# A change to a kernel

A Trainium2 kernel in raw Bass. Each change is traced through the code before it is run; then its result is given, and at the end why.

## The inputs

The reference program's inputs, by name, type and shape:

~~~text
x: float32 [64, 64, 256]
ctx_1024: float32 [64, 64, 128]
g_xattn: float32 [1]
g_ffn: float32 [1]
L0_xattn_Wq: float32 [256, 256]
L0_xattn_bq: float32 [256]
L0_xattn_Wk: float32 [128, 256]
L0_xattn_bk: float32 [256]
L0_xattn_Wv: float32 [128, 256]
L0_xattn_bv: float32 [256]
L0_xattn_Wkv_dca: float32 [128, 512]
L0_xattn_bkv_dca: float32 [512]
L0_xattn_qn_w: float32 [16]
L0_xattn_qn_b: float32 [16]
L0_xattn_kn_w: float32 [16]
L0_xattn_kn_b: float32 [16]
L0_xattn_kn_dca_w: float32 [16]
L0_xattn_kn_dca_b: float32 [16]
L0_xattn_Wo: float32 [256, 256]
L0_xattn_bo: float32 [256]
L0_ffn_gate_weight: float32 [8, 256]
L0_ffn_w_gate: float32 [8, 176, 256]
L0_ffn_w_up: float32 [8, 176, 256]
L0_ffn_w_down: float32 [8, 256, 176]
L0_ffn_sw_gate: float32 [352, 256]
L0_ffn_sw_up: float32 [352, 256]
L0_ffn_sw_down: float32 [256, 352]
~~~

## The kernel

This version passes the check below. Parts that the changes do not touch are left out, as marked.

~~~python
from contextlib import ExitStack
import concourse.bass as bass
from concourse import mybir
ALU = mybir.AluOpType
ACT = mybir.ActivationFunctionType
AX = mybir.AxisListType
F32 = mybir.dt.float32
F32R = mybir.dt.float32r
I32 = mybir.dt.int32
P = 128
def gated_cross_attention_and_moe(nc, a, out):
    T, D = a["x"].shape
    W = D + 2
    NS = 64
    NQ = T // NS
    NM, ND = 48, 16
    NK = NM + ND
    HD = 16
    H = D // HD
    NT = T // P
    DC = D // P
    G = P // 32
    SCALE = float(HD) ** -0.5
    RSQRT_SEED = 0x5F3759DF
    E = a["gateT"].shape[1]
    EBITS = (E - 1).bit_length()
    F = 176
    FS = 2 * F
    NE = (2 * T + E * (P - 1)) // P
    NE += -NE % 4
    CUTS = {"sh": [(k, min(k + P, FS)) for k in range(0, FS, P)], "ex": [(k, min(k + P, F)) for k in range(0, F, P)]}
    with ExitStack() as ctx:
        def sb(name, shape, dt=F32):
            return ctx.enter_context(nc.sbuf_tensor(name, shape, dt))
        def pb(name, shape, dt=F32):
            return ctx.enter_context(nc.psum_tensor(name, shape, dt))
        def sem(name):
            return ctx.enter_context(nc.semaphore(name))
        ident = sb("ident", [P, P])
        proj = [sb(f"proj_{n}", [P, 8, D], F32R) for n in "hl"]
        WQ, WKM, WVM, WKD, WVD, WO = 0, 2, 3, 4, 5, 6
# ... lines 42 to 56 left out
        WALL = a["w_all"].shape[1]
        PIECE = 384
        NPIECE = WALL // PIECE
# ... lines 60 to 67 left out
        yTs = [sb(f"yT_{n}", [P, 2, 2, 2, NK], F32R) for n in "hl"]
        xTs = [sb(f"xT_{n}", [P, 2, DC, P], F32R) for n in "hl"]
        hTs = [sb(f"hT_{n}", [P, 2, 3, P], F32R) for n in "hl"]
        idx = sb("idx", [P, 4, 2], mybir.dt.uint32)
        dest = sb("dest", [P, 4, 1], mybir.dt.uint32)
        c15 = sb("c15", [P, 2 * H])
        pad_row = sb("pad_row", [P, W])
        X = sb("X", [P, NT, D])
        st1 = sb("st1", [P, NT, 6])
        mv1 = sb("mv1", [P, NT, 2])
        rstd1 = sb("rstd1", [P, NT])
        rstd2 = sb("rstd2", [P, NT])
        st2 = sb("st2", [P, 2, 6])
        mvr = sb("mvr", [P, 2, 2])
        mv2 = sb("mv2", [P, NT, 2])
        ARENA = 10 * 1024 + 512
        arena = sb("arena", [P, ARENA])
        used = [0]
        def take(*shape, dt=F32):
            n = 1
            for d in shape:
                n *= d
            at, used[0] = used[0], used[0] + n
            assert used[0] <= ARENA
            ap = arena[:, at:at + n]
            if dt != F32:
                ap = ap.bitcast(dt)
            names = "abcde"[:len(shape)]
            return ap.rearrange("p (" + " ".join(names) + ") -> p " + " ".join(names),
                                **dict(zip(names, shape))) if len(shape) > 1 else ap
        y_in = take(2, P)
# ... lines 99 to 101 left out
        var = take(2, 2 * H)
        hv = take(2, 2 * H)
        seed = take(2, 2 * H, dt=I32)
# ... lines 105 to 110 left out
        S = take(2, G, 4, NK)
# ... lines 112 to 114 left out
        PT = take(G, DC, P)
        early = PT.rearrange("p g c n -> p (g c n)")
        xm = take(2, D)
# ... lines 118 to 166 left out
        p_c = pCO[:, 0:256].rearrange("p (c n) -> p c n", c=DC)
# ... lines 168 to 173 left out
        s_yz, s_yh = sem("y_zeros"), sem("y_high")
# ... lines 175 to 191 left out
        s_yl = [sem(f"y_loaded{n}") for n in range(2)]
# ... lines 193 to 200 left out
        s_xn, s_tx, s_xh, s_xl = sem("xn_ready"), sem("xnT_in_psum"), sem("xnT_high"), sem("xnT_rest")
        s_pqk, s_raw, s_proj, s_sq, s_vev = sem("qk_projected"), sem("qk_copied"), sem("v_projected"), sem("squared"), sem("v_ready")
        s_vr, s_seed, s_var = sem("var_summed"), sem("seed_shifted"), sem("seed_ready")
        s_nw, s_rs = sem("newton_step"), sem("rstd_ready")
        s_qk, s_tq, s_qe = sem("qk_normed"), sem("qkT_in_psum"), sem("qkT_ready")
        s_sc, s_max, s_mx = sem("scores_ready"), sem("max_ready"), sem("max_subtracted")
        s_ex, s_sum, s_rd = sem("exp_ready"), sem("sums_ready"), sem("reciprocal_ready")
        s_nm, s_pt, s_pe = sem("probs_ready"), sem("probsT_in_psum"), sem("probsT_ready")
        s_pv, s_ch, s_cl, s_wo = sem("ctxT_in_psum"), sem("ctxT_high"), sem("ctxT_rest"), sem("attn_out")
        s_res, s_b2, s_l2 = sem("residual_added"), sem("ln2_bn"), sem("ln2_stats")
        s_out = sem("out_written")
        s_passed = {nc.gpsimd: sem("pool_passed"), nc.tensor: sem("pe_passed"), nc.scalar: sem("act_passed")}
        block = ctx.enter_context(nc.Block())
        def ge(eng, s, value):
            if not isinstance(value, int) or value > 0:
                eng.wait_ge(s, value)
        def settle(eng):
            eng.sem_inc(s_passed[eng], 1)
        def over_tiles(eng, step, n=NT, unroll=2, low=0, ahead=2):
            first = 4
            rounds = (n - ahead - first) // unroll
            for i in range(low, first):
                step(i, i % unroll)
            with eng.Fori(first // unroll, first // unroll + rounds) as r:
                for b in range(unroll):
                    step(r * unroll + b, b)
            for i in range(first + rounds * unroll, n + 2):
                step(i, i % unroll)
        def over_attention(eng, step):
            over_tiles(eng, step, NT, 4, -3, 4)
        def passes(t, b, each, ring=4):
            return (t // ring) * each if isinstance(t, int) else (t - b) * (each // ring)
        def at_tile(ap, t, width=1):
            return ap[:, t * width:(t + 1) * width] if isinstance(t, int) else ap[:, bass.ds(t * width, width)]
        def real(t, n=NT):
            return not isinstance(t, int) or 0 <= t < n
        def heads(ap):
            return ap.rearrange("p (h d) -> p h d", d=HD)
        xs = nc.dram_tensor("rows_by_expert", [NE * P, W], F32, kind="Internal").ap()
        ys = nc.dram_tensor("outputs_by_token", [2 * T + 4 * P, D], F32, kind="Internal").ap()
        def row_tile(dram, t):
            return dram[t * P:(t + 1) * P] if isinstance(t, int) else dram[bass.ts(t, P)]
        bank = [pS[:, 0, :], pS[:, 1, :], pS[:, 2, :], pS[:, 3, :], pQK[:], pV[:],
                pT[:].rearrange("p a c n -> p (a c n)"), pCO[:]]
        def gate_up(k, b):
            if k == "sh":
                return bank[2 * b][:, 0:FS], bank[2 * b + 1][:, 0:FS]
            return bank[2 * b][:, 0:F], bank[2 * b][:, F:2 * F]
        p_xT, p_hT, p_y = bank[4], bank[5], bank[6]
        def ffn_pe(pe, k, n):
# ... lines 251 to 256 left out
            def load_expert(t, tb):
                if tb == 0:
                    r = t // 4
                    pe.reg_load(four, te[0:1, r:r + 1] if isinstance(t, int) else te[0:1, bass.ds(r, 1)])
                pe.reg_alu(regs[tb], four, EBITS * tb, ALU.logical_shift_right)
                pe.reg_alu(regs[tb], regs[tb], (1 << EBITS) - 1, ALU.bitwise_and)
            def products(dst, pairs):
                last = len(pairs) - 1
                for m, ((xh, xl), (wh, wl)) in enumerate(pairs):
                    pe.matmul(dst, xh, wl, start=(m == 0), stop=False)
                    pe.matmul(dst, xl, wh, start=False, stop=False)
                    r = pe.matmul(dst, xh, wh, start=False, stop=(m == last))
                return r
            def step(i, b):
                b2, o = b % 2, 1 - b % 2
                def transpose_x(t, tb):
                    if k == "sh":
                        pe.wait_ge(s["x"], t + 1)
                        src = x2[:, tb, :]
                    else:
                        pe.wait_ge(s_xs[tb], passes(t, tb, 16) + 16)
                        src = rows_in[:, tb, :]
                    ge(pe, s["xl"], t)
                    for c in range(DC):
                        m = pe.transpose(p_xT[:, c * P:(c + 1) * P], src[:, c * P:(c + 1) * P], ident[:])
                    m.then_inc(s["xt"], 1)
                if isinstance(i, int) and i == 0:
                    transpose_x(0, 0)
                    if k == "ex":
                        load_expert(0, 0)
                if real(i + 1, n):
                    transpose_x(i + 1, (b + 1) % 4)
                if real(i - 1, n):
                    pe.wait_ge(s["h"], i)
                    ge(pe, s["hl"], i - 1)
                    for m, (k0, k1) in enumerate(cuts):
                        r = pe.transpose(p_hT[0:k1 - k0, m * P:(m + 1) * P], hid[:, o, k0:k1], ident[:])
                    r.then_inc(s["ht"], 1)
                if real(i, n):
                    pe.wait_ge(s["xl"], i + 1)
                    ge(pe, s["h"], i - 1)
                    x = [(xTs[0][:, b2, c, :], xTs[1][:, b2, c, :]) for c in range(DC)]
                    if k == "sh":
                        for m, dst in enumerate(gate_up(k, b2)):
                            r = products(dst, [(x[c], [w[:, c, m * FS:(m + 1) * FS] for w in sgu]) for c in range(DC)])
                    else:
                        e = pe.snap(regs[b], min_val=0, max_val=E - 1)
                        cols = bass.ds(e * (2 * F), 2 * F)
                        r = products(bank[2 * b2][:, 0:2 * F], [(x[c], [w[:, c, cols] for w in gu]) for c in range(DC)])
                    r.then_inc(s["gu"], 1)
                if k == "ex" and real(i + 1, n):
                    load_expert(i + 1, (b + 1) % 4)
                if real(i - 2, n):
                    t = i - 2
                    pe.wait_ge(s["hl"], t + 1)
                    ge(pe, s["yd"], t)
                    h = [(hTs[0][0:k1 - k0, b2, m, :], hTs[1][0:k1 - k0, b2, m, :]) for m, (k0, k1) in enumerate(cuts)]
                    if k == "sh":
                        w = [[w[0:k1 - k0, m, :] for w in sdn] for m, (k0, k1) in enumerate(cuts)]
                    else:
                        e = pe.snap(regs[(b - 2) % 4], min_val=0, max_val=E - 1)
                        w = [[w[0:k1 - k0, m, bass.ds(e * D, D)] for w in dn] for m, (k0, k1) in enumerate(cuts)]
                    products(p_y[:, 0:D], list(zip(h, w))).then_inc(s["y"], 1)
# ... lines 320 to 322 left out
            def high_x(t, b):
                act.wait_ge(s["xt"], t + 1)
                ge(act, s["gu"], t - 1)
                act.activation(xTs[0][:, b].rearrange("p c n -> p (c n)"), p_xT[:, 0:D], ACT.Copy).then_inc(s["xh"], 1)
            def step(i, b):
                e, o = b % 2, 1 - b % 2
                if isinstance(i, int) and i == 0:
                    high_x(0, 0)
                if real(i + 1, n):
                    high_x(i + 1, o)
                if real(i - 1, n):
                    act.wait_ge(s["ht"], i)
                    ge(act, s["y"], i - 2)
                    for m, (k0, k1) in enumerate(cuts):
                        r = act.activation(hTs[0][0:k1 - k0, o, m, :], p_hT[0:k1 - k0, m * P:(m + 1) * P], ACT.Copy)
                    r.then_inc(s["hh"], 1)
                if real(i, n):
                    act.wait_ge(s["gu"], i + 1)
                    ge(act, s["h"], i - 1)
                    act.activation(sg[:, e, 0:cuts[-1][1]], gate_up(k, e)[0], ACT.Silu).then_inc(s["silu"], 1)
                if k == "ex" and real(i - 2, n):
                    act.wait_ge(s["y"], i - 1)
                    r = (b - 2) % 4
                    ge(act, s_ys[r], passes(i - 2, r, 16))
                    act.activation(y_sb[:, r, :], p_y[:, 0:D], ACT.Copy).then_inc(s["yd"], 1)
            over_tiles(act, step, n, 4)
        def ffn_dve(dve, k, n, make_x):
            s, cuts = ffn[k], CUTS[k]
            def rest_x(t, b):
                dve.wait_ge(s["xh"], t + 1)
                ge(dve, s["gu"], t - 1)
                dve.tensor_tensor(xTs[1][:, b].rearrange("p c n -> p (c n)"), p_xT[:, 0:D],
                                  xTs[0][:, b].rearrange("p c n -> p (c n)").bitcast(F32), ALU.subtract).then_inc(s["xl"], 1)
            def step(i, b):
                e, o = b % 2, 1 - b % 2
                if isinstance(i, int) and i == 0:
                    if make_x:
                        for t in range(3):
                            make_x(t, t)
                    rest_x(0, 0)
                if real(i + 1, n):
                    rest_x(i + 1, o)
                if real(i - 1, n):
                    dve.wait_ge(s["hh"], i)
                    ge(dve, s["y"], i - 2)
                    for m, (k0, k1) in enumerate(cuts):
                        r = dve.tensor_tensor(hTs[1][0:k1 - k0, o, m, :], p_hT[0:k1 - k0, m * P:(m + 1) * P],
                                              hTs[0][0:k1 - k0, o, m, :].bitcast(F32), ALU.subtract)
                    r.then_inc(s["hl"], 1)
                if real(i, n):
                    dve.wait_ge(s["silu"], i + 1)
                    ge(dve, s["ht"], i - 1)
                    w = cuts[-1][1]
                    dve.tensor_tensor(hid[:, e, 0:w], sg[:, e, 0:w], gate_up(k, e)[1], ALU.mult).then_inc(s["h"], 1)
                if make_x and real(i + 3, n):
                    make_x(i + 3, (b + 3) % 4)
                if k == "ex" and real(i, n):
                    dve.wait_ge(s_xs[b], passes(i, b, 16) + 16)
                    dve.tensor_scalar(rank_off[:, b:b + 1], rows_in[:, b, D + 1:W], at_tile(te_f, i), float(T),
                                      ALU.not_equal, ALU.mult).then_inc(s_second, 1)
                    dve.tensor_scalar(pad_off[:, b:b + 1], rows_in[:, b, D + 1:W], -1.0, float(P * b),
                                      ALU.is_equal, ALU.mult).then_inc(s_second, 1)
                    dve.wait_ge(s_second, 2 * i + 2)
                    ge(dve, s_ys[b], passes(i, b, 16))
                    dve.scalar_tensor_tensor(out=dest[:, b, :], in0=rank_off[:, b:b + 1], scalar=rows_in[:, b, D:D + 1],
                                             in1=pad_off[:, b:b + 1], op0=ALU.add, op1=ALU.add).then_inc(s_dest, 1)
                if k == "sh" and real(i - 2, n):
                    t = i - 2
                    dve.wait_ge(s["y"], i - 1)
                    dve.scalar_tensor_tensor(out=X[:, t, :], in0=p_y[:, 0:D], scalar=tg[:, 1:2], in1=X[:, t, :],
                                             op0=ALU.mult, op1=ALU.add).then_inc(s["yd"], 1)
            over_tiles(dve, step, n, 4, ahead=3)
        def route(dve):
            count = [0]
            def done(ins):
                count[0] += 1
                ins.then_inc(s_rs_, 1)
                dve.wait_ge(s_rs_, count[0])
            def over_e(v):
                return v.unsqueeze(2).broadcast_to([P, NT, E])
            def over_t(v):
                return v.unsqueeze(1).broadcast_to([P, NT, E])
# ... lines 405 to 407 left out
            done(dve.tensor_reduce(r1, p_lg, AX.X, ALU.max))
            dve.tensor_tensor(lg, p_lg, over_e(r1), ALU.subtract).then_inc(s_rx, 1)
            dve.wait_ge(s_re, 1)
            done(dve.tensor_reduce(r1, lg, AX.X, ALU.add))
# ... lines 412 to 414 left out
            for w, oh, e in ((w1, oh1, e1), (w2, oh2, r2)):
# ... lines 416 to 420 left out
                if w is w1:
                    done(dve.scalar_tensor_tensor(out=lg, in0=oh, scalar=-2.0, in1=lg, op0=ALU.mult, op1=ALU.add))
            dve.tensor_tensor(both, oh1, oh2, ALU.add).then_inc(s_oh, 1)
            done(dve.tensor_tensor(wsum, w1, w2, ALU.add))
            done(dve.tensor_scalar(wsum, wsum, 1e-20, None, ALU.add))
# ... lines 426 to 468 left out
        N_W, N_K = 9 * 16, 7 * 16
        Q = NT // 4
        @block.sync
        def _(sp):
            def load_y(t, b):
                if real(t):
                    ge(sp, s_y, t - 1)
                    src = a["ctxT"][:, bass.ts(t, P)] if not isinstance(t, int) else a["ctxT"][:, t * P:(t + 1) * P]
                    sp.dma_start(y_in[:, b, :], src).then_inc(s_yl[b], 16)
            for dst, src in (
                (w_in[:, WQ:WQ + DC], a["wq"].rearrange("(c p) n -> p c n", p=P)),
# ... lines 480 to 484 left out
            ):
                sp.dma_start(dst, src).then_inc(s_w, 16)
            for n in range(4):
                sp.dma_start(X[:, n * Q:(n + 1) * Q, :],
# ... lines 489 to 492 left out
                (gateT[:], a["gateT"].rearrange("(c p) n -> p c n", p=P)), (tri[:], a["tri"]), (ones[:], a["ones"]),
                (pad_row[:, D:W], a["pad"]), (e_idx[:], a["e_idx"]), (j_idx[:], a["j_idx"]), (tok_idx[:], a["tok_idx"]),
            ):
                sp.dma_start(dst, src).then_inc(s_k, 16)
            def attention_io(i, b):
                load_y(i + 4, b % 2)
                if real(i, NPIECE):
                    ge(sp, s_split, i - 1)
                    sp.dma_start(stage[:, b % 2, :], at_tile(a["w_all"], i, PIECE)).then_inc(s_ws[b % 2], 16)
                if isinstance(i, int) and i == 2:
                    sp.wait_ge(s_zero, 2)
                    sp.wait_ge(s_k, N_K)
                    zeros = pad_row[:].unsqueeze(1).broadcast_to([P, NE, W])
                    sp.dma_start(xs.rearrange("(t p) d -> p t d", p=P), zeros).then_inc(s_zf, 16)
            over_attention(sp, attention_io)
            def load_rows(j, b):
                if real(j, NE):
                    ge(sp, ffn["ex"]["xt"], j - 3)
                    ge(sp, s_dest, j - 3)
                    sp.dma_start(rows_in[:, b, :], row_tile(xs, j)).then_inc(s_xs[b], 16)
            def expert_io(i, b):
                load_rows(i + 3, (b + 3) % 4)
            for done in s_sc1:
                sp.wait_ge(done, NT // 4 * 32)
            for j in range(3):
                load_rows(j, j)
            over_tiles(sp, expert_io, NE, 4, ahead=3)
            def load_outputs(t, b):
                if real(t):
                    ge(sp, s_os[b], passes(t, b, 16))
                    both_ranks = ys[0:2 * T, :].rearrange("(r t) d -> t r d", r=2)
                    sp.dma_start(g[:, b], row_tile(both_ranks, t)).then_inc(s_g[b], 16)
            def store_out(t, b):
                if real(t):
                    sp.wait_ge(s_cmb, t + 1)
                    sp.dma_start(row_tile(out, t), g[:, b, 1, :]).then_inc(s_os[b], 16)
            def combine_io(i, b):
                load_outputs(i + 2, (b + 2) % 4)
                store_out(i, b)
            for done in s_ys:
                sp.wait_ge(done, NE // 4 * 16)
            for t in range(2):
                load_outputs(t, t)
            over_tiles(sp, combine_io, unroll=4)
            for n in range(4):
                sp.wait_ge(s_os[n], NT // 4 * 16)
        @block.gpsimd
        def _(pool):
# ... lines 541 to 543 left out
                               pattern=[[-1, P]], channel_multiplier=1).then_inc(s_id, 1)
            pool.memset(pad_row[:, 0:D], 0.0)
            pool.memset(c15[:], 1.5)
            pool.memset(vbd[:], 0.0).then_inc(s_zero, 1)
            pool.memset(yTs[0][:].bitcast(F32), 0.0).then_inc(s_yz, 1)
            pool.memset(yTs[1][:].bitcast(F32), 0.0).then_inc(s_yz, 1)
            pool.memset(rows_r[:].bitcast(F32), 0.0).then_inc(s_zero, 1)
            pool.wait_ge(s_yz, 2)
            def spread_y(t, b):
                ge(pool, s_yl[b], (t - b) * 8 + 16 if not isinstance(t, int) else (t // 2 + 1) * 16)
                ge(pool, s_proj, t - 1)
                settle(pool)
                yi = y_in[:, b, :].rearrange("p (s k) -> p s k", s=2)
                for n, (k0, k1) in enumerate(((0, NM), (NM, NK))):
                    m = pool.tensor_copy(yTs[0][:, b, n, :, k0:k1], yi[:, :, k0:k1])
                m.then_inc(s_yh, 1)
                pool.wait_ge(s_yh, t + 1)
                for n, (k0, k1) in enumerate(((0, NM), (NM, NK))):
                    m = pool.tensor_tensor(yTs[1][:, b, n, :, k0:k1], yi[:, :, k0:k1],
                                           yTs[0][:, b, n, :, k0:k1].bitcast(F32), ALU.subtract)
                m.then_inc(s_y, 1)
            def newton(t, b):
                pool.wait_ge(s_var, t + 1)
                y0 = seed[:, b, :].bitcast(F32)
                chain = t * 12
                for n in range(3):
# ... lines 570 to 573 left out
                    pool.wait_ge(s_nw, chain + 4 * n + 1)
                    pool.tensor_tensor(yt[:, b, :], yt[:, b, :], hv[:, b, :], ALU.mult).then_inc(s_nw, 1)
                    pool.wait_ge(s_nw, chain + 4 * n + 2)
                    pool.tensor_tensor(yt[:, b, :], yt[:, b, :], c15[:], ALU.add).then_inc(s_nw, 1)
                    pool.wait_ge(s_nw, chain + 4 * n + 3)
                    if n == 0:
# ... lines 580 to 583 left out
            def normalise(t, b):
                pool.wait_ge(s_rd, t + 1)
                for n, (k0, k1) in enumerate(((0, NM), (NM, NK))):
                    p = S[:, b, :, :, k0:k1].rearrange("p g c k -> p (g c) k")
                    r = den[:, b, n, :].unsqueeze(2).broadcast_to([P, H, k1 - k0])
                    pool.tensor_tensor(p, p, r, ALU.mult).then_inc(s_nm, 1)
            def step(i, b):
                even, odd = b % 2, (b + 1) % 2
                if real(i + 3):
                    spread_y(i + 3, odd)
                if real(i + 2):
                    newton(i + 2, even)
                if real(i):
                    normalise(i, even)
                if real(i, NPIECE):
                    pool.wait_ge(s_high, i + 1)
                    settle(pool)
                    pool.tensor_tensor(at_tile(w_all[1], i, PIECE), stage[:, even, :],
                                       at_tile(w_all[0], i, PIECE).bitcast(F32), ALU.subtract).then_inc(s_split, 1)
            over_attention(pool, step)
            pool.wait_ge(s_zf, 16)
            pool.wait_ge(s_pos, 1)
            def places(i, b):
                for n, pos in enumerate((pos1, pos2)):
                    m = pool.tensor_copy(idx[:, b, n:n + 1], pos[:, i:i + 1] if isinstance(i, int) else pos[:, bass.ds(i, 1)])
                m.then_inc(s_idx, 1)
                return [bass.IndirectOffsetOnAxis(ap=idx[:, b, n:n + 1], axis=0) for n in range(2)]
            def scatter(i, b):
                if real(i):
                    ge(pool, s_sc1[b], passes(i, b, 32))
                    settle(pool)
                    to = places(i, b)
                    pool.wait_ge(s_idx, i + 1)
                    pool.wait_ge(ffn["sh"]["x"], i + 1)
                    settle(pool)
                    for n in range(2):
                        pool.indirect_dma_start(xs, to[n], x2_row[:, b, :], None).then_inc(s_sc1[b], 16)
            over_tiles(pool, scatter, unroll=4)
            def scatter_back(i, b):
                if real(i, NE):
                    pool.wait_ge(s_dest, i + 1)
                    pool.wait_ge(ffn["ex"]["yd"], i + 1)
                    settle(pool)
                    to = bass.IndirectOffsetOnAxis(ap=dest[:, b, 0:1], axis=0)
                    pool.indirect_dma_start(ys, to, y_sb[:, b, :], None).then_inc(s_ys[b], 16)
            over_tiles(pool, scatter_back, NE, 4)
        @block.scalar
        def _(act):
            act.wait_ge(s_w, N_W)
            act.activation(masks_r[:], row_masks, ACT.Copy)
            act.wait_ge(s_cen, 1)
            act.wait_ge(s_zero, 2)
            act.activation(rows_r[0:4, :], rows, ACT.Copy).then_inc(s_rh, 1)
            for n in range(2):
                act.activation(proj[0][:, 4 * n:4 * n + 4], w_in[:, 4 * n:4 * n + 4], ACT.Copy).then_inc(s_wh, 1)
            act.wait_ge(s_st, 1)
            act.activation(rstd1[:, 0:Q], rstd1[:, 0:Q], ACT.Sqrt).then_inc(s_rt, 1)
            def step(i, b):
                even, odd = b % 2, (b + 1) % 2
                if real(i + 2):
                    t = i + 2
                    act.wait_ge(s_pqk, t + 1)
                    ge(act, s_vr, t)
                    act.activation(sq, pQK[:], ACT.Square).then_inc(s_sq, 1)
                    ge(act, s_tq, t - 1)
                    act.activation(qk[:, even, :], pQK[:], ACT.Copy).then_inc(s_raw, 1)
                if real(i):
                    act.wait_ge(s_mx, 2 * (i + 1))
                    act.activation(S[:, even], S[:, even], ACT.Exp, scale=SCALE).then_inc(s_ex, 1)
                if real(i - 1):
                    t = i - 1
                    act.wait_ge(s_pt, t + 1)
                    ge(act, s_pv, t)
                    act.activation(PT.rearrange("p g c n -> p g (c n)"), p_pt, ACT.Copy).then_inc(s_pe, 1)
                if real(i + 1):
                    t = i + 1
                    act.wait_ge(s_tq, t + 1)
                    ge(act, s_sc, t - 1)
                    act.activation(qT[:, odd].rearrange("p c n -> p (c n)"), pT[:, 0].rearrange("p c n -> p (c n)"),
                                   ACT.Identity, scale=vecs[:, 0:1], bias=vecs[:, 1:2])
                    for par in range(2):
                        for n, (k0, k1) in enumerate(((0, NM), (NM, NK))):
                            m = act.activation(
                                kT[:, odd, :, par, :, k0:k1],
                                pT[:, 1].rearrange("p c (s k) -> p c s k", s=2)[:, :, :, k0:k1],
                                ACT.Identity, scale=kvec[:, par, 2 * n:2 * n + 1], bias=kvec[:, par, 2 * n + 1:2 * n + 2])
                    m.then_inc(s_qe, 1)
                if real(i - 1):
                    t = i - 1
                    act.wait_ge(s_pv, t + 1)
                    ge(act, s_wo, t - 1)
                    act.activation(hTs[0][:, odd, 0:DC], p_c, ACT.Copy).then_inc(s_ch, 1)
                if real(i, NPIECE):
                    n = (i - even) * 8 + 16 if not isinstance(i, int) else (i // 2 + 1) * 16
                    act.wait_ge(s_ws[even], n)
                    settle(act)
                    act.activation(at_tile(w_all[0], i, PIECE), stage[:, even, :], ACT.Copy).then_inc(s_high, 1)
                if real(i + 3):
                    t = i + 3
                    act.wait_ge(s_tx, t + 1)
                    ge(act, s_pqk, t - 1)
                    act.activation(xTs[0][:, odd].rearrange("p c n -> p (c n)"), p_x, ACT.Copy).then_inc(s_xh, 1)
                if real(i + 2):
                    t = i + 2
                    act.wait_ge(s_proj, t + 1)
                    ge(act, s_pv, t - 3)
                    pairs = p_v.rearrange("p (j h d) -> p j h d", h=2, d=HD)
                    for s in range(2):
                        for par in range(2):
                            m = act.activation(vbd[64 * par:64 * par + 64, (b + 2) % 4, s, :, par, :],
                                               pairs[64 * s:64 * s + 64, :, par, :], ACT.Copy)
                    m.then_inc(s_vev, 1)
            def attention(i, b):
                step(i, b)
                if isinstance(i, int) and i == -1:
                    act.wait_ge(s_st, 2)
                    act.activation(rstd1[:, Q:NT], rstd1[:, Q:NT], ACT.Sqrt).then_inc(s_rt, 1)
                    act.activation(tg[:], gates[:], ACT.Tanh).then_inc(s_tg, 1)
            over_attention(act, attention)
            act.wait_ge(s_v2, 1)
            act.activation(rstd2[:], rstd2[:], ACT.Sqrt).then_inc(s_rt2, 1)
            def evac_x2T(i, b):
                if real(i):
                    act.wait_ge(s_t2, i + 1)
                    ge(act, s_lg, i - 3)
                    act.activation(x2T[:, b].rearrange("p c n -> p (c n)"), bank[b][:, 0:D], ACT.Copy).then_inc(s_e2, 1)
            over_tiles(act, evac_x2T, unroll=4)
            act.wait_ge(s_rx, 1)
# ... lines 712 to 715 left out
        def _(pe):
            def parts(dst, pairs, bias=None):
                for m, ((xh, xl), (wh, wl)) in enumerate(pairs):
                    pe.matmul(dst, xh, wl, start=(m == 0), stop=False)
                    pe.matmul(dst, xl, wh, start=False, stop=False)
                    pe.matmul(dst, xh, wh, start=False, stop=False)
                return pe.matmul(dst, masks_r[:], rows_r[:, bias * D:(bias + 1) * D], start=False, stop=True)
            def project(t, b):
                pe.wait_ge(s_xl, t + 1)
                pe.wait_ge(s_y, t + 1)
                ge(pe, s_raw, t)
                w = lambda n: [p[:, n, :] for p in proj]
                x = [[p[:, b, c, :] for p in xTs] for c in range(DC)]
                y = [[p[:, b, n].rearrange("p s k -> p (s k)") for p in yTs] for n in range(2)]
                parts(pQK[:, 0:D], [(x[c], w(WQ + c)) for c in range(DC)], 0)
                parts(pQK[:, D:2 * D], [(y[0], w(WKM)), (y[1], w(WKD))], 1).then_inc(s_pqk, 1)
            def project_v(t, b):
                ge(pe, s_vev, t)
                y = [[p[:, b, n].rearrange("p s k -> p (s k)") for p in yTs] for n in range(2)]
                parts(p_v, [(y[n], [p[:, w, :] for p in proj]) for n, w in enumerate((WVM, WVD))], 2).then_inc(s_proj, 1)
            def step(i, b):
                even, odd = b % 2, (b + 1) % 2
                if real(i):
                    pe.wait_ge(s_qe, i + 1)
                    ge(pe, s_mx, 2 * i)
                    ge(pe, s_pe, i - 1)
                    for c in range(DC):
                        for s in range(2):
                            for g in range(G):
                                m = pe.matmul(p_sc[64 * s:64 * s + 64, g, c * P:(c + 1) * P],
                                              qT[32 * g:32 * g + 32, even, c, 64 * s:64 * s + 64],
                                              kT[32 * g:32 * g + 32, even, c, :, s, :], start=True, stop=True)
                    m.then_inc(s_sc, 1)
                if real(i + 2):
                    project(i + 2, even)
                if real(i - 2):
                    t = i - 2
                    pe.wait_ge(s_cl, t + 1)
                    parts(p_o, [([h[:, even, c] for h in hTs], [p[:, WO + c, :] for p in proj]) for c in range(DC)],
                          3).then_inc(s_wo, 1)
                if real(i - 1):
                    t = i - 1
                    pe.wait_ge(s_nm, 2 * (t + 1))
                    if real(i):
                        pe.wait_ge(s_mx, 2 * (i + 1))
                    for g in range(G):
                        for c in range(DC):
                            m = pe.transpose(p_pt[:, g, c * P:(c + 1) * P],
                                             S[:, odd, g, 2 * c:2 * c + 2, :].rearrange("p h k -> p (h k)"), ident[:])
                    m.then_inc(s_pt, 1)
                if real(i + 1):
                    t = i + 1
                    pe.wait_ge(s_qk, t + 1)
                    if real(i + 2):
                        pe.wait_ge(s_xl, i + 3)
                    for n in range(2):
                        for c in range(DC):
                            m = pe.transpose(pT[:, n, c, :], qk[:, odd, n * D + c * P:n * D + (c + 1) * P], ident[:])
                    m.then_inc(s_tq, 1)
                if real(i - 1):
                    t = i - 1
                    pe.wait_ge(s_pe, t + 1)
                    ge(pe, s_res, t)
                    for s in range(2):
                        for c in range(DC):
                            for g in range(G):
                                m = pe.matmul(p_c[32 * g:32 * g + 32, c, 64 * s:64 * s + 64],
                                              vbd[:, (b - 1) % 4, s, G * c + g].rearrange("p h d -> p (h d)"),
                                              PT[:, g, c, 64 * s:64 * s + 64], start=True, stop=True)
                    m.then_inc(s_pv, 1)
                if real(i + 2):
                    project_v(i + 2, even)
                if real(i + 3):
                    t = i + 3
                    pe.wait_ge(s_xn, t + 1)
                    ge(pe, s_qe, t - 1)
                    for c in range(DC):
                        m = pe.transpose(p_x[:, c * P:(c + 1) * P], xn[:, odd, c * P:(c + 1) * P], ident[:])
                    m.then_inc(s_tx, 1)
# ... lines 795 to 821 left out
        def _(dve):
# ... lines 823 to 825 left out
            for w, s in cases:
                dve.tensor_reduce(s, heads(w), AX.X, ALU.add).then_inc(s_c, 1)
            dve.wait_ge(s_c, 5)
            dve.tensor_scalar(csum[:, 0:4], csum[:, 0:4], 1.0 / HD, None, ALU.mult).then_inc(s_c, 1)
            dve.tensor_scalar(bsum[:], bsum[:], 1.0 / HD, None, ALU.mult).then_inc(s_c, 1)
            dve.wait_ge(s_c, 7)
            for w, s in cases:
# ... lines 833 to 837 left out
            def ln1_stats(n):
                dve.wait_ge(s_x[n], 16)
                for t in range(n * Q, (n + 1) * Q):
                    m = dve.bn_stats(st1[:, t, :], X[:, t, :])
                m.then_inc(s_bn, 1)
                dve.wait_ge(s_bn, n + 1)
                for t in range(n * Q, (n + 1) * Q):
                    m = dve.bn_aggr(mv1[:, t, :], st1[:, t, :])
                m.then_inc(s_mv, 1)
            def ln1_var(k0, k1):
                dve.tensor_scalar(rstd1[:, k0:k1], mv1[:, k0:k1, 1], 1e-5, None, ALU.add).then_inc(s_st, 1)
            ln1_stats(0)
            dve.wait_ge(s_mv, 1)
            ln1_var(0, Q)
            dve.wait_ge(s_cen, 1)
            dve.wait_ge(s_rh, 1)
            dve.tensor_tensor(rows_r[32:36, :], rows, rows_r[0:4, :].bitcast(F32), ALU.subtract).then_inc(s_tidy, 1)
            for n in range(2):
                dve.wait_ge(s_wh, n + 1)
                dve.tensor_tensor(proj[1][:, 4 * n:4 * n + 4], w_in[:, 4 * n:4 * n + 4],
                                  proj[0][:, 4 * n:4 * n + 4].bitcast(F32), ALU.subtract).then_inc(s_tidy, 1)
            dve.wait_ge(s_rt, 1)
            dve.reciprocal(rstd1[:, 0:Q], rstd1[:, 0:Q]).then_inc(s_r1, 1)
            dve.wait_ge(s_r1, 1)
            def norm_x(t, b):
                ge(dve, s_tx, t - 1)
                dve.tensor_scalar(xn[:, b, :], X[:, t, :], mv1[:, t, 0:1], at_tile(rstd1, t),
                                  ALU.subtract, ALU.mult).then_inc(s_xn, 1)
            def variances(t, b):
                dve.wait_ge(s_sq, t + 1)
                ge(dve, s_rs, t - 1)
                dve.tensor_reduce(var[:, b, :], heads(sq), AX.X, ALU.add).then_inc(s_vr, 1)
                dve.wait_ge(s_vr, t + 1)
                dve.tensor_scalar(var[:, b, :], var[:, b, :], 1.0 / HD, 1e-6, ALU.mult, ALU.add).then_inc(s_seed, 1)
                dve.wait_ge(s_seed, 3 * t + 1)
                dve.tensor_scalar(hv[:, b, :], var[:, b, :], -0.5, None, ALU.mult).then_inc(s_seed, 1)
                dve.tensor_scalar(seed[:, b, :], var[:, b, :].bitcast(I32), 1, None, ALU.arith_shift_right).then_inc(s_seed, 1)
                dve.wait_ge(s_seed, 3 * t + 3)
                dve.tensor_scalar(seed[:, b, :], seed[:, b, :], -1, RSQRT_SEED, ALU.mult, ALU.add).then_inc(s_var, 1)
            def step(i, b):
                even, odd = b % 2, (b + 1) % 2
                if real(i):
                    dve.wait_ge(s_sc, i + 1)
                    ge(dve, s_pt, i - 1)
                    sc = p_sc.rearrange("p g (c k) -> p g c k", k=NK)
                    for n, (k0, k1) in enumerate(((0, NM), (NM, NK))):
                        dve.tensor_reduce(mx[:, even, n], sc[:, :, :, k0:k1], AX.X, ALU.max).then_inc(s_max, 1)
                    for n, (k0, k1) in enumerate(((0, NM), (NM, NK))):
                        dve.wait_ge(s_max, 2 * i + 1 + n)
                        dve.tensor_tensor(S[:, even, :, :, k0:k1], sc[:, :, :, k0:k1],
                                          mx[:, even, n].unsqueeze(3).broadcast_to([P, G, 4, k1 - k0]),
                                          ALU.subtract).then_inc(s_mx, 1)
                if real(i + 1):
                    t = i + 1
                    dve.wait_ge(s_rs, t + 1)
                    dve.wait_ge(s_raw, t + 1)
                    dve.tensor_tensor(heads(qk[:, odd, :]), heads(qk[:, odd, :]),
                                      ya[:, odd, :].unsqueeze(2).broadcast_to([P, 2 * H, HD]), ALU.mult).then_inc(s_qk, 1)
                if real(i - 2):
                    t = i - 2
                    dve.wait_ge(s_wo, t + 1)
                    dve.scalar_tensor_tensor(out=xm[:, even, :], in0=p_o, scalar=tg[:, 0:1], in1=X[:, t, :],
                                             op0=ALU.mult, op1=ALU.add).then_inc(s_res, 1)
                if real(i + 2):
                    variances(i + 2, even)
                if real(i):
                    dve.wait_ge(s_ex, i + 1)
                    ge(dve, s_nm, 2 * (i - 1))
                    for n, (k0, k1) in enumerate(((0, NM), (NM, NK))):
                        dve.tensor_reduce(den[:, even, n, :], S[:, even, :, :, k0:k1].rearrange("p g c k -> p (g c) k"), AX.X,
                                          ALU.add).then_inc(s_sum, 1)
                    dve.wait_ge(s_sum, 2 * (i + 1))
                    dve.reciprocal(den[:, even], den[:, even]).then_inc(s_rd, 1)
                if real(i + 4):
                    norm_x(i + 4, even)
                if real(i - 1):
                    t = i - 1
                    dve.wait_ge(s_ch, t + 1)
                    dve.tensor_tensor(hTs[1][:, odd, 0:DC], p_c, hTs[0][:, odd, 0:DC].bitcast(F32),
                                      ALU.subtract).then_inc(s_cl, 1)
                if real(i + 3):
                    dve.wait_ge(s_xh, i + 4)
                    dve.tensor_tensor(xTs[1][:, odd].rearrange("p c n -> p (c n)"), p_x,
                                      xTs[0][:, odd].rearrange("p c n -> p (c n)").bitcast(F32), ALU.subtract).then_inc(s_xl, 1)
                if real(i - 2):
                    t = i - 2
                    dve.wait_ge(s_res, t + 1)
                    dve.bn_stats(st2[:, even, :], xm[:, even, :]).then_inc(s_b2, 1)
                    dve.wait_ge(s_b2, 2 * t + 1)
                    dve.tensor_scalar(X[:, t, :], xm[:, even, :], 1.0, None, ALU.mult)
                    dve.bn_aggr(mvr[:, even, :], st2[:, even, :]).then_inc(s_b2, 1)
                    dve.wait_ge(s_b2, 2 * t + 2)
                    dve.tensor_scalar(mv2[:, t, :], mvr[:, even, :], 1.0, None, ALU.mult).then_inc(s_l2, 1)
            norm_x(0, 0)
            def attention(i, b):
                step(i, b)
                if isinstance(i, int) and i < 0:
                    ln1_stats(i + 4)
                if isinstance(i, int) and i == -1:
                    dve.wait_ge(s_mv, 4)
                    ln1_var(Q, NT)
                if isinstance(i, int) and i == 0:
                    dve.wait_ge(s_rt, 2)
                    dve.reciprocal(rstd1[:, Q:NT], rstd1[:, Q:NT]).then_inc(s_r1, 1)
                    dve.wait_ge(s_r1, 2)
                    dve.wait_ge(s_tg, 1)
            over_attention(dve, attention)
            dve.wait_ge(s_k, N_K)
            dve.wait_ge(s_l2, NT)
            dve.tensor_scalar(rstd2[:], mv2[:, :, 1], 1e-5, None, ALU.add).then_inc(s_v2, 1)
            dve.wait_ge(s_rt2, 1)
            dve.reciprocal(rstd2[:], rstd2[:]).then_inc(s_r2, 1)
            dve.wait_ge(s_r2, 1)
            def norm_2(i, b):
                return dve.tensor_scalar(x2[:, b, :], X[:, i, :], mv2[:, i, 0:1],
                                         rstd2[:, i:i + 1] if isinstance(i, int) else rstd2[:, bass.ds(i, 1)],
                                         ALU.subtract, ALU.mult)
            def x2_step(i, b):
                if real(i):
                    ge(dve, s_t2, i - 3)
                    norm_2(i, b).then_inc(s_n2, 1)
            over_tiles(dve, x2_step, unroll=4)
            route(dve)
            def x2_again(i, b):
                ge(dve, ffn["sh"]["xt"], i - 3)
                ge(dve, s_sc1[b], passes(i, b, 32))
                norm_2(i, b)
                dve.tensor_scalar(x2_row[:, b, D:W], token_e1[:, i, :], 1.0, None, ALU.mult).then_inc(ffn["sh"]["x"], 1)
            ffn_dve(dve, "sh", NT, x2_again)
            ffn_dve(dve, "ex", NE, None)
            dve.tensor_scalar(w1, w1, tg[:, 1:2], None, ALU.mult).then_inc(s_o1, 1)
            dve.tensor_scalar(w2, w2, tg[:, 1:2], None, ALU.mult).then_inc(s_o1, 1)
            dve.wait_ge(s_o1, 2)
            def combine(i, b):
                if real(i):
                    dve.wait_ge(s_g[b], passes(i, b, 16) + 16)
                    dve.scalar_tensor_tensor(out=g[:, b, 0, :], in0=g[:, b, 0, :], scalar=at_tile(w1, i), in1=X[:, i, :],
                                             op0=ALU.mult, op1=ALU.add).then_inc(s_o1, 1)
                    dve.wait_ge(s_o1, i + 3)
                    dve.scalar_tensor_tensor(out=g[:, b, 1, :], in0=g[:, b, 1, :], scalar=at_tile(w2, i), in1=g[:, b, 0, :],
                                             op0=ALU.mult, op1=ALU.add).then_inc(s_cmb, 1)
            over_tiles(dve, combine, unroll=4)
def layout(np, i):
    f = lambda n: np.asarray(i[n])
    T, D = 4096, 256
    HD = 16
# ... lines 984 to 998 left out
    vec = [np.tile(f("L0_xattn_" + n), 8) for n in ("qn_w", "qn_b", "kn_w", "kn_b", "kn_dca_w", "kn_dca_b")]
    par = (np.arange(128) // HD % 2)
    def lay(w):
        k = w.shape[0]
        w = np.concatenate([w, np.zeros((-k % 128,) + w.shape[1:], w.dtype)])
        return np.ascontiguousarray(w.reshape(-1, 128, *w.shape[1:]).swapaxes(0, 1)).reshape(128, -1)
# ... lines 1005 to 1009 left out
    return {
# ... lines 1011 to 1019 left out
        "e_idx": np.tile(np.arange(8, dtype=np.float32), (128, 1)),
        "tok_idx": np.arange(T, dtype=np.float32).reshape(32, 128).T,
        "pad": np.stack([T + np.arange(128), np.full(128, -1)], axis=1).astype(np.float32),
        "j_idx": np.tile(np.arange(72, dtype=np.float32), (128, 1)),
    }
def kernel(**inputs):
# ... lines 1026 to 1030 left out
    for name, array in layout(_np, inputs).items():
        array = _np.ascontiguousarray(array)
        arrays[f"in_{name}_dram"] = array
        aps[name] = nc.dram_tensor(f"in_{name}_dram", array.shape, mybir.dt.from_np(array.dtype), kind="ExternalInput").ap()
    out = nc.dram_tensor("out_dram", (4096, 256), F32, kind="ExternalOutput").ap()
# ... lines 1036 to 1039 left out
~~~

## The check

Each version is built for the chip and then run in the instruction-level simulator with its race detector on. The run must end, and the outputs must be finite and agree with the reference within bounds. A version can fail by a data race, a semaphore race, a deadlock, NaN or inf, wrong values, a read of memory that it has not written, or a refusal by the build. The simulator fills memory that was never written with NaN and refuses most reads of bytes that still belong to an earlier tile.

## Change 1, to the kernel above

~~~diff
--- before.py
+++ after.py
@@ -78,7 +78,6 @@
         rstd1 = sb("rstd1", [P, NT])
         rstd2 = sb("rstd2", [P, NT])
         st2 = sb("st2", [P, 2, 6])
-        mvr = sb("mvr", [P, 2, 2])
         mv2 = sb("mv2", [P, NT, 2])
         ARENA = 10 * 1024 + 512
         arena = sb("arena", [P, ARENA])
@@ -208,7 +207,7 @@
         s_nm, s_pt, s_pe = sem("probs_ready"), sem("probsT_in_psum"), sem("probsT_ready")
         s_pv, s_ch, s_cl, s_wo = sem("ctxT_in_psum"), sem("ctxT_high"), sem("ctxT_rest"), sem("attn_out")
         s_res, s_b2, s_l2 = sem("residual_added"), sem("ln2_bn"), sem("ln2_stats")
-        s_out = sem("out_written")
+        s_xw = [sem(f"x_replaced{n}") for n in range(2)]
         s_passed = {nc.gpsimd: sem("pool_passed"), nc.tensor: sem("pe_passed"), nc.scalar: sem("act_passed")}
         block = ctx.enter_context(nc.Block())
         def ge(eng, s, value):
@@ -499,6 +498,11 @@
                 if real(i, NPIECE):
                     ge(sp, s_split, i - 1)
                     sp.dma_start(stage[:, b % 2, :], at_tile(a["w_all"], i, PIECE)).then_inc(s_ws[b % 2], 16)
+                if real(i - 2):
+                    t = i - 2
+                    sp.wait_ge(s_res, t + 1)
+                    sp.dma_start(X[:, t, :] if isinstance(t, int) else X[:, bass.ds(t, 1), :].rearrange("p a d -> p (a d)"),
+                                 xm[:, b % 2, :]).then_inc(s_xw[b % 2], 16)
                 if isinstance(i, int) and i == 2:
                     sp.wait_ge(s_zero, 2)
                     sp.wait_ge(s_k, N_K)
@@ -550,14 +554,8 @@
             pool.memset(rows_r[:].bitcast(F32), 0.0).then_inc(s_zero, 1)
             pool.wait_ge(s_yz, 2)
             def spread_y(t, b):
-                ge(pool, s_yl[b], (t - b) * 8 + 16 if not isinstance(t, int) else (t // 2 + 1) * 16)
-                ge(pool, s_proj, t - 1)
-                settle(pool)
+                pool.wait_ge(s_yh, t + 1)
                 yi = y_in[:, b, :].rearrange("p (s k) -> p s k", s=2)
-                for n, (k0, k1) in enumerate(((0, NM), (NM, NK))):
-                    m = pool.tensor_copy(yTs[0][:, b, n, :, k0:k1], yi[:, :, k0:k1])
-                m.then_inc(s_yh, 1)
-                pool.wait_ge(s_yh, t + 1)
                 for n, (k0, k1) in enumerate(((0, NM), (NM, NK))):
                     m = pool.tensor_tensor(yTs[1][:, b, n, :, k0:k1], yi[:, :, k0:k1],
                                            yTs[0][:, b, n, :, k0:k1].bitcast(F32), ALU.subtract)
@@ -638,8 +636,18 @@
                 act.activation(proj[0][:, 4 * n:4 * n + 4], w_in[:, 4 * n:4 * n + 4], ACT.Copy).then_inc(s_wh, 1)
             act.wait_ge(s_st, 1)
             act.activation(rstd1[:, 0:Q], rstd1[:, 0:Q], ACT.Sqrt).then_inc(s_rt, 1)
+            def high_y(t, b):
+                act.wait_ge(s_yz, 2)
+                ge(act, s_yl[b], passes(t, b, 16, 2) + 16)
+                ge(act, s_proj, t - 1)
+                yi = y_in[:, b, :].rearrange("p (s k) -> p s k", s=2)
+                for n, (k0, k1) in enumerate(((0, NM), (NM, NK))):
+                    m = act.activation(yTs[0][:, b, n, :, k0:k1], yi[:, :, k0:k1], ACT.Copy)
+                m.then_inc(s_yh, 1)
             def step(i, b):
                 even, odd = b % 2, (b + 1) % 2
+                if real(i + 3):
+                    high_y(i + 3, odd)
                 if real(i + 2):
                     t = i + 2
                     act.wait_ge(s_pqk, t + 1)
@@ -868,12 +876,10 @@
                 ge(dve, s_rs, t - 1)
                 dve.tensor_reduce(var[:, b, :], heads(sq), AX.X, ALU.add).then_inc(s_vr, 1)
                 dve.wait_ge(s_vr, t + 1)
-                dve.tensor_scalar(var[:, b, :], var[:, b, :], 1.0 / HD, 1e-6, ALU.mult, ALU.add).then_inc(s_seed, 1)
-                dve.wait_ge(s_seed, 3 * t + 1)
-                dve.tensor_scalar(hv[:, b, :], var[:, b, :], -0.5, None, ALU.mult).then_inc(s_seed, 1)
-                dve.tensor_scalar(seed[:, b, :], var[:, b, :].bitcast(I32), 1, None, ALU.arith_shift_right).then_inc(s_seed, 1)
-                dve.wait_ge(s_seed, 3 * t + 3)
-                dve.tensor_scalar(seed[:, b, :], seed[:, b, :], -1, RSQRT_SEED, ALU.mult, ALU.add).then_inc(s_var, 1)
+                dve.tensor_scalar(hv[:, b, :], var[:, b, :], -0.5 / HD, -0.5e-6, ALU.mult, ALU.add).then_inc(s_seed, 1)
+                dve.tensor_scalar(seed[:, b, :].bitcast(F32), var[:, b, :], 1.0 / HD, 1e-6, ALU.mult, ALU.add).then_inc(s_seed, 1)
+                dve.wait_ge(s_seed, 2 * t + 2)
+                dve.tensor_scalar(seed[:, b, :], seed[:, b, :], -0.5, float(RSQRT_SEED), ALU.mult, ALU.add).then_inc(s_var, 1)
             def step(i, b):
                 even, odd = b % 2, (b + 1) % 2
                 if real(i):
@@ -896,6 +902,7 @@
                 if real(i - 2):
                     t = i - 2
                     dve.wait_ge(s_wo, t + 1)
+                    ge(dve, s_xw[b % 2], passes(t, b % 2, 16, 2))
                     dve.scalar_tensor_tensor(out=xm[:, even, :], in0=p_o, scalar=tg[:, 0:1], in1=X[:, t, :],
                                              op0=ALU.mult, op1=ALU.add).then_inc(s_res, 1)
                 if real(i + 2):
@@ -910,11 +917,15 @@
                     dve.reciprocal(den[:, even], den[:, even]).then_inc(s_rd, 1)
                 if real(i + 4):
                     norm_x(i + 4, even)
-                if real(i - 1):
-                    t = i - 1
-                    dve.wait_ge(s_ch, t + 1)
-                    dve.tensor_tensor(hTs[1][:, odd, 0:DC], p_c, hTs[0][:, odd, 0:DC].bitcast(F32),
-                                      ALU.subtract).then_inc(s_cl, 1)
+                if real(i - 1) or real(i - 2):
+                    if real(i - 2):
+                        dve.wait_ge(s_b2, i - 1)
+                    if real(i - 1):
+                        dve.wait_ge(s_ch, i)
+                        dve.tensor_tensor(hTs[1][:, odd, 0:DC], p_c, hTs[0][:, odd, 0:DC].bitcast(F32),
+                                          ALU.subtract).then_inc(s_cl, 1)
+                    if real(i - 2):
+                        dve.bn_aggr(mv2[:, i - 2, :], st2[:, even, :]).then_inc(s_l2, 1)
                 if real(i + 3):
                     dve.wait_ge(s_xh, i + 4)
                     dve.tensor_tensor(xTs[1][:, odd].rearrange("p c n -> p (c n)"), p_x,
@@ -923,11 +934,6 @@
                     t = i - 2
                     dve.wait_ge(s_res, t + 1)
                     dve.bn_stats(st2[:, even, :], xm[:, even, :]).then_inc(s_b2, 1)
-                    dve.wait_ge(s_b2, 2 * t + 1)
-                    dve.tensor_scalar(X[:, t, :], xm[:, even, :], 1.0, None, ALU.mult)
-                    dve.bn_aggr(mvr[:, even, :], st2[:, even, :]).then_inc(s_b2, 1)
-                    dve.wait_ge(s_b2, 2 * t + 2)
-                    dve.tensor_scalar(mv2[:, t, :], mvr[:, even, :], 1.0, None, ALU.mult).then_inc(s_l2, 1)
             norm_x(0, 0)
             def attention(i, b):
                 step(i, b)
@@ -944,6 +950,8 @@
             over_attention(dve, attention)
             dve.wait_ge(s_k, N_K)
             dve.wait_ge(s_l2, NT)
+            for done in s_xw:
+                dve.wait_ge(done, NT // 2 * 16)
             dve.tensor_scalar(rstd2[:], mv2[:, :, 1], 1e-5, None, ALU.add).then_inc(s_v2, 1)
             dve.wait_ge(s_rt2, 1)
             dve.reciprocal(rstd2[:], rstd2[:]).then_inc(s_r2, 1)
~~~

### Trace

1. The diff, hunk by hunk.
 - `mvr` (SBUF, [P,2,2]) goes away; `mv2` stays.
 - `s_out` is replaced by the pair `s_xw[0..1]`.
 - SP gains, at step i for t = i-2, a wait on `s_res` and a DMA `xm[:, b % 2]` -> `X[:, t]`, incrementing `s_xw[b % 2]` by 16.
 - Pool `spread_y` loses the high copy, the waits on `s_yl` and `s_proj`, and one `settle`. It now opens with a wait on `s_yh`.
 - ScalarE gains `high_y(t, b)`, which writes `yTs[0]` from `y_in` and increments `s_yh`.
 - DVE `variances`: `hv` comes straight from the sum, `var` is no longer rewritten, and `seed` gets the float variance. Two `s_seed` increments per tile instead of three.
 - DVE xm writer: a wait on `s_xw`.
 - DVE `s_cl` block: now also waits on `s_b2` and runs `bn_aggr` into `mv2`, incrementing `s_l2`.
 - DVE tail block: keeps only the wait on `s_res` and `bn_stats` with one `s_b2` increment.
 - After attention, DVE waits for both `s_xw` at NT/2*16 = 256.

2. Names. `mvr` was used only by the two removed lines and `s_out` has no printed use. `s_xw` is created before the Block.

3. SP store. At i=2, t=0: `sp.wait_ge(s_res, 1)`, then the DMA of xm slot 0 to X[:,0,:]. Does anything still read X[:,0,:]? `norm_x(0, 0)`, the LN1 statistics and the residual read all precede the `s_res` increment on DVE's FIFO queue, so the residual instruction's completion covers them. In the loop, `X[:, bass.ds(t, 1), :]` rearranged has shape [P, D], equal to the source. SBUF to SBUF without a cast is legal on SP.

4. xm reuse. At t=2 the writer waits `s_xw[0] >= passes(2, 0, 16, 2)` = (2//2)*16 = 16, the DMA of t=0. At t=3, `s_xw[1] >= 16`. A middle trip in registers, t=10, b%2=0: (10-0)*8 = 80, five DMAs (t=0,2,4,6,8). Each semaphore has at most one DMA in flight, since the next xm write waits for the last. The full multiple of 16 means landed data, as the Trainium skill's page on DMA bandwidth and descriptors states. The end count is 16 DMAs * 16 = 256 per semaphore, matching NT/2*16.

5. `high_y`. Step i=-3 handles t=0 in slot odd = (-3 % 2 + 1) % 2 = 0, value (0//2)*16+16 = 16. t=1 waits `s_yl[1] >= 16`, t=2 waits `s_yl[0] >= 32`. In registers (t-b)*8+16 gives 96 at t=10, b=0, the same as the removed expression. Is the zeroing by Pool ordered? `act.wait_ge(s_yz, 2)` closes that.

6. Can SP refill `y_in` under a reader? `load_y` for t waits `s_y >= t-1`, meaning Pool's subtraction of t-2 is done. That subtraction waited `s_yh >= t-1`, so ScalarE's read of t-2 is done too. Is `yTs[1]` overwritten while PE reads it? `high_y` waits `s_proj >= t-1` before it increments `s_yh`, and Pool starts after `s_yh`, so the removed `s_proj` wait is carried through ScalarE. The removed `settle` incremented `s_passed`, for which no printed wait exists. What the race detector makes of its absence after the `s_yl` wait is not shown, but the chain `s_yl` wait, `s_yh`, `s_y`, next DMA orders the later increment behind the ScalarE read.

7. Does `high_y` at the head of ScalarE's step block the ring? At i it waits `s_proj >= i+2`, which is `project_v(i+1)` of PE step i-1. That needs `s_vev >= i+1`, given at ScalarE step i-2, and `s_pe`, `s_qe` values given at ScalarE step i-1 or earlier. No edge leads back to ScalarE step i.

8. Seeds. `s_seed` now receives 2 per tile: t=0 waits 2, t=1 waits 4, t=31 waits 64. `hv` = -0.5*(sum/16 + 1e-6), the old value. The bits v of the float variance are read as int32, and the ALU forms magic - 0.5*v in fp32. Formerly v>>1 was negated and added in fp32 too. The difference is rounding-sized in a Newton seed. `var` slot b is rewritten at t+2 only by DVE, and `seed` and `hv` reuse stays behind `ge(dve, s_rs, t - 1)`. Newton's own lines are partly left out.

9. The new aggregation. The printed `s_b2` increment is the one on `bn_stats`, one per tile, tile t in step t+2. The order inside a DVE step is now: scores, qk, residual, variances, sums, `norm_x`, then
 `dve.wait_ge(s_b2, i - 1)`, the `s_cl` subtraction, `bn_aggr(mv2[:, i - 2, :], ...)`, the `s_xl` subtraction, and only then `dve.wait_ge(s_res, t + 1)` with `bn_stats(...).then_inc(s_b2, 1)`.
 Question: has `bn_stats` of tile i-2 been issued when its wait is reached?

10. By hand. Steps i=-3..0: `real(i-2)` is false, no `s_b2` wait. Step i=1: `real(0)` is true, so `s_cl` of t=0 is produced. `real(-1)` is false, so neither wait nor `bn_stats`. `s_b2` = 0.
 Step i=2: `real(0)` is true for i-2. The block waits `s_b2 >= 1`. The only instruction that can bring 1 is `bn_stats` of t=0, which stands at the end of this same step, behind the wait in the same program. DVE's program blocks there with `s_b2` = 0.

11. Could another count fill it? The old code gave two increments per tile, but also only from the tail block, and none for t<0. No printed instruction of another engine touches `s_b2`, and no preload exists. i=2 is a Python integer in the unrolled head (`low=-3`, `first=4`), so the wait is emitted with constant 1. Had step 2 passed, every later step would ask for i-1 when i-2 had been issued; the pattern is one short everywhere.

12. Consequence. DVE never gives `s_cl` = 2 for t=1, so PE stops at `s_cl` for t=1 in its step 3. ScalarE and Pool then run out of inputs, and SP stops at `s_res` for t=1. Nothing frees DVE.

13. Weighing. The SP store, the xm ring, the moved high copy and the seed arithmetic close in steps 3 to 8; the missing `settle` is at most a possibility. The self-wait of step 10 occurs on every schedule, in the first tile to be aggregated. The version should stop for ever with DVE waiting for `s_b2 >= 1`.

Verdict before the run: it deadlocks (chance of passing: 2 in 100).

### Result

The version deadlocked.

~~~text
DeadlockException: Deadlock detected!
simulate(): machine quiescent with 8 timeline(s) still parked — deadlock:
  Core 0: DVE waits for an instruction of its own.
  The program has branches, so an instruction said to be still to come may never run.
  Core 0: DVE is stuck at I-4918 (EventSemaphore, just before kernel.py:925): ln2_bn (Sem223) is 0 and must be >= 1. DVE I-4924 (BNStats, kernel.py:936) would add 1, but comes 4 instructions after this wait, on the same engine; 11 more instructions would add to it.
  Core 0: ACT is stuck at I-1484 (EventSemaphore, just before kernel.py:655): qk_projected (Sem196) is 5 and must be >= 6. PE I-2546 (Matmult, kernel.py:730) would add 1, but comes 14 instructions after I-2532, where PE is stuck; 6 more instructions would add to it.
  Core 0: PE is stuck at I-2532 (EventSemaphore, just before kernel.py:727): xnT_rest (Sem195) is 5 and must be >= 6. DVE I-4922 (TensorTensor, kernel.py:931) would add 1, but comes 3 instructions after I-4918, where DVE is stuck; 6 more instructions would add to it.
  Core 0: SP is stuck at I-98 (DMACopy, kernel.py:504): residual_added (Sem222) is 1 and must be >= 2. DVE I-4937 (TensorScalarPtr, kernel.py:906) would add 1, but comes 12 instructions after I-4918, where DVE is stuck; 10 more instructions would add to it.
  Core 0: PL is stuck at I-599 (TensorTensor, kernel.py:571): seed_ready (Sem203) is 5 and must be >= 6. DVE I-4945 (TensorScalarPtr, kernel.py:882) would add 1, but comes 17 instructions after I-4918, where DVE
~~~

## Trying a fix

Step 10 found it: DVE at line 925 needs `ln2_bn` (`s_b2`) at 1 and it is 0, while the `bn_stats` of line 936 stands 4 instructions later on DVE. The repair must issue `bn_stats` before its wait; lowering the count would let `bn_aggr` read `st2` too early.

~~~diff
--- before.py
+++ after.py
@@ -920,4 +920,6 @@
                 if real(i - 1) or real(i - 2):
                     if real(i - 2):
+                        dve.wait_ge(s_res, i - 1)
+                        dve.bn_stats(st2[:, even, :], xm[:, even, :]).then_inc(s_b2, 1)
                         dve.wait_ge(s_b2, i - 1)
                     if real(i - 1):
@@ -931,8 +933,4 @@
                     dve.tensor_tensor(xTs[1][:, odd].rearrange("p c n -> p (c n)"), p_x,
                                       xTs[0][:, odd].rearrange("p c n -> p (c n)").bitcast(F32), ALU.subtract).then_inc(s_xl, 1)
-                if real(i - 2):
-                    t = i - 2
-                    dve.wait_ge(s_res, t + 1)
-                    dve.bn_stats(st2[:, even, :], xm[:, even, :]).then_inc(s_b2, 1)
             norm_x(0, 0)
             def attention(i, b):
~~~

At step i the moved `bn_stats` raises `s_b2` to i-1, which the wait behind it asks for. Its wait on `s_res` is met by the residual issued earlier in the same step, so no new edge crosses engines. The `xm` and `st2` slots keep their alternation. The remaining risk is a second fault in what the stop hid: the register trips of `high_y` without `settle`, the `X` stores, or the seed values. These closed by hand, so a pass is likely. Chance of passing: 86 in 100.

The patched version passed the check.

The pass confirms the new order for all tiles, together with the `xm` stores, `high_y` without a `settle` and the shorter seed chain; no run tested those alone, and the patched version was not run on a chip. The patch cures the fault. Nothing now stands between `bn_stats` and its wait, so the `s_cl` subtraction queues behind its completion. Moving the wait and `bn_aggr` to the tail, behind `bn_stats`, would also mend the order; that form was not run.

## Why change 1 failed

An engine whose program is blocked cannot reach a later increment of its own; this follows from the code and from the message, which says that DVE waits for an instruction of its own. Before the change, `bn_stats`, its wait and `bn_aggr` stood in that order in one tail block, so each `s_b2` count was issued before it was asked for.

A chip would be harmed too (not run): the Trainium skill's page on debugging hangs names unsatisfiable semaphore waits as a cause of hangs.

The trace in hindsight. Steps 9 and 10 decided it: the order inside DVE's step, then i=2 by hand with `s_b2` = 0. Step 12 is false in "PE stops at `s_cl` for t=1 in its step 3". In PE step 3, `project(i + 2, even)` comes before the `s_cl` wait, so PE stops at `pe.wait_ge(s_xl, t + 1)` with t=5, at 5 of 6. The SP claim there, `s_res` for t=1, agrees with the message. Step 6 left the dropped `settle` in `spread_y` open; the patched version passed without it, so the race detector accepts its absence. The remark on Newton rested partly on left-out lines, without weight in the verdict.

To carry over. When a change splits a producer and its consumer on one engine into separate blocks of a step, write out that engine's order up to the first trip that has the wait, and check that the increments its count needs, from this trip or an earlier one, are issued before it.
